# A change to a kernel

A Trainium2 kernel in raw Bass. Each change is traced through the code before it is run; then its result is given, and at the end why.

## The inputs

The reference program's inputs, by name, type and shape:

~~~text
x: float32 [16, 256, 512]
ctx_512: float32 [16, 256, 128]
L0_attn_Wq: float32 [3, 512, 512]
L0_attn_Wk: float32 [3, 512, 512]
L0_attn_Wv: float32 [3, 512, 512]
L0_attn_fc_w: float32 [512, 512]
L0_attn_fc_b: float32 [512]
L0_xattn_Wq: float32 [512, 512]
L0_xattn_Wkv_expand: float32 [1024, 128]
L0_xattn_Wout: float32 [512, 512]
L0_ffn_gate_w: float32 [64, 512]
L0_ffn_w_gate: float32 [64, 512, 352]
L0_ffn_w_up: float32 [64, 512, 352]
L0_ffn_w_down: float32 [64, 352, 512]
L0_ffn_sh_gate: float32 [704, 512]
L0_ffn_sh_up: float32 [704, 512]
L0_ffn_sh_down: float32 [512, 704]
~~~

## The kernel

This version passes the check below. Parts that the changes do not touch are left out, as marked.

~~~python
import math
from contextlib import ExitStack
import concourse.bass as bass
from concourse import mybir
F32 = mybir.dt.float32
F16 = mybir.dt.float16
U32 = mybir.dt.uint32
ALU = mybir.AluOpType
ACT = mybir.ActivationFunctionType
AX = mybir.AxisListType
P = 128
B, N, E = 16, 256, 512
T = B * N
H = 3
NH, HD, L = 16, 32, 128
NX, F, TOPK, CAP = 64, 352, 6, 128
FS = 2 * F
EC = E // P
NB = N // P
FC = 3
F_START = [0, P, F - P]
SC6 = 6
S_START = [0, P, 2 * P, 3 * P, 4 * P, FS - P]
EPS = 1e-5
W_SCALE = 64.0
SLOTS = NX * CAP
DUMMY = T
NO_SLOT = 16384.0
PASSES = [(0, 0), (0, 1), (1, 0)]
class Memory:
    def __init__(self, nc, stack):
        self.nc, self.stack = nc, stack
    def sb(self, name, shape, dt):
        return self.stack.enter_context(self.nc.sbuf_tensor(name, shape, dt))
    def ps(self, name, shape, dt):
        return self.stack.enter_context(self.nc.psum_tensor(name, shape, dt))
    def sem(self, name):
        return self.nc.alloc_semaphore(name)
def own_wait(eng, taken):
    eng.sem_inc(taken, 1)
def inverse_root(dve, link, out, variance, tmp):
    v, bits, t = tmp[:, 0], tmp[:, 1], tmp[:, 2]
    link(dve.tensor_scalar(v, variance, EPS, None, ALU.add))
    link(dve.tensor_scalar(bits.bitcast(U32), v.bitcast(U32), 1, None, ALU.logical_shift_right))
    link(dve.tensor_scalar(out.bitcast(U32), bits.bitcast(U32), -1.0, float(0x5F3759DF), ALU.mult, ALU.add))
    for _ in range(3):
        link(dve.tensor_tensor(t, out, out, ALU.mult))
        link(dve.scalar_tensor_tensor(t, t, -0.5, v, ALU.mult, ALU.mult))
        link(dve.scalar_tensor_tensor(out, t, 1.5, out, ALU.add, ALU.mult))
def build(nc, x, xT, ctxT, wq, wk, wv, fcT, fcb, xwqT, wkvT, woutT, gateT, w_gate, w_up, w_down,
          sgT, suT, sdT, out):
    x2_d = nc.dram_tensor("x2_rows", (T + CAP, E), F32).ap()
    x2T_d = nc.dram_tensor("x2_transposed", (T // P, P, 2 * EC * P), F16).ap()
    table_d = nc.dram_tensor("slot_table", (SLOTS, 2), U32).ap()
    moe_d = nc.dram_tensor("expert_sums", (T + CAP, E), F32).ap()
    with ExitStack() as outer:
# ... lines 57 to 64 left out
        with ExitStack() as s:
            mem = Memory(nc, s)
            w = dict(
                A=mem.sb("A_split", [P, 2, H, EC, E], F16),
                M=mem.sb("M_split", [P, 2, H, EC, E], F16),
# ... lines 70 to 86 left out
            with ExitStack() as t:
                attend(nc, Memory(nc, t), ident, w, z_cols, x, xT, ctxT, x2_d, x2T_d, table_d, moe_d)
        with ExitStack() as s:
            experts(nc, Memory(nc, s), ident, z, w_gate, w_up, w_down, x2_d, x2T_d, table_d, moe_d, stage,
                    sgT, suT, sdT)
        with ExitStack() as s:
            finish(nc, Memory(nc, s), moe_d, z, out)
def prepare(nc, mem, ident, w, z_cols, wq, wk, wv, fcT, fcb, xwqT, wkvT, woutT, gateT):
    NSTAGE = 4
# ... lines 96 to 105 left out
    def rows(a):
        return a.rearrange("(c p) n -> p c n", p=P)
# ... lines 108 to 117 left out
    def operands_split(kind, h):
        return 2 + 3 * h if kind == "M" else 4 + 3 * h
# ... lines 120 to 127 left out
    def at(n):
        src, dst, cols = items[n]
        st = stage[:, n % NSTAGE, 0:cols]
        return st.rearrange("p (c n) -> p c n", c=src.shape[1]), dst
    with nc.Block() as block:
        @block.sync
        def _(sp):
            for n in range(len(items)):
                if n >= NSTAGE:
                    sp.wait_ge(low, n - NSTAGE + 1)
                sp.dma_start(at(n)[0], items[n][0]).then_inc(staged[n % NSTAGE], 16)
            sp.dma_start(w["bias"][:, :], fcb.rearrange("(a n) -> a n", a=1).broadcast_to([P, E]))\
              .then_inc(bias_in, 16)
            sp.wait_ge(bias_in, 16)
# ... lines 142 to 145 left out
            def then_wait(ins):
                ins.then_inc(step, 1)
                done[0] += 1
                pool.wait_ge(step, done[0])
# ... lines 150 to 166 left out
            pool.iota(w["iota"][:, :], pattern=[[1, NX]], base=0, channel_multiplier=0,
                      allow_small_or_imprecise_dtypes=True).then_inc(const, 1)
            pool.iota(w["first"][:, :], pattern=[[CAP, NX]], base=0, channel_multiplier=0,
                      allow_small_or_imprecise_dtypes=True).then_inc(const, 1)
            pool.iota(w["token"][:, :], pattern=[[P, NB]], base=0, channel_multiplier=1,
                      allow_small_or_imprecise_dtypes=True).then_inc(const, 1)
            then_wait(pool.iota(empty_id[:, :], pattern=[[0, NX]], base=DUMMY, channel_multiplier=1,
                                allow_small_or_imprecise_dtypes=True))
            then_wait(pool.memset(w["empty"][:, :, :].bitcast(F32), 0.0))
            pool.tensor_copy(w["empty"][:, :, 0], empty_id[:, :]).then_inc(const, 1)
            pool.wait_ge(const, 9)
        @block.scalar
        def _(act):
            def split(n):
                act.wait_ge(staged[n % NSTAGE], 16 * (n // NSTAGE + 1))
                src, dst = at(n)
                act.activation(dst(0), src, ACT.Copy, scale=W_SCALE).then_inc(high, 1)
            n = 0
            for j, (kind, h, c) in enumerate(folds):
                while n < min(len(items), operands_split(kind, h) + (c + 1) // 2):
                    split(n)
                    n += 1
                act.wait_ge(folded, j + 1)
                act.activation(w[kind][:, 0, h, c, :], bank[j % 4][:, :], ACT.Copy,
                               scale=1.0 / W_SCALE ** 2).then_inc(fold_high, 1)
            while n < len(items):
                split(n)
                n += 1
            act.wait_ge(high, len(items))
            act.wait_ge(fold_high, len(folds))
        @block.vector
        def _(dve):
            def split(n):
                dve.wait_ge(high, n + 1)
                src, dst = at(n)
                dve.scalar_tensor_tensor(dst(1), src, W_SCALE, dst(0), ALU.mult, ALU.subtract)\
                   .then_inc(low, 1)
            n = 0
            for j, (kind, h, c) in enumerate(folds):
                while n < min(len(items), operands_split(kind, h) + (c + 1) // 2):
                    split(n)
                    n += 1
                dve.wait_ge(fold_high, j + 1)
                dve.scalar_tensor_tensor(w[kind][:, 1, h, c, :], bank[j % 4][:, :], 1.0 / W_SCALE ** 2,
                                         w[kind][:, 0, h, c, :], ALU.mult, ALU.subtract)\
                   .then_inc(fold_low, 1)
            while n < len(items):
                split(n)
                n += 1
            dve.wait_ge(low, len(items))
            dve.wait_ge(fold_low, len(folds))
        @block.tensor
        def _(pe):
            for j, (kind, h, c) in enumerate(folds):
                pe.wait_ge(low, operands_split(kind, h))
                if j >= 4:
                    pe.wait_ge(fold_low, j - 3)
                left = (vs if kind == "M" else qs)
                right = fs if kind == "M" else ks
                k = 0
                for d in range(EC):
                    for a, b in PASSES:
                        moving = right[:, b, d, :] if kind == "M" else right[:, b, h, d, :]
                        last = pe.matmul(bank[j % 4][:, :], left[:, a, h, d, c * P:(c + 1) * P], moving,
                                         start=(k == 0), stop=(k == 3 * EC - 1))
                        k += 1
                last.then_inc(folded, 1)
BODY = [
    ("Y", 0, 0), ("Y", 0, 1), ("V", 0, 0), ("V", 0, 1), ("T", 0, 0), ("T", 1, 0), ("K", 0, 0),
    ("K", 1, 0), ("TX", 0, 0), ("TX", 1, 0), ("Q", 0, 0), ("Q", 1, 0), ("R", 0, 0), ("C", 0, 0),
    ("C", 1, 0), ("CT", 0, 0), ("M", 0, 0), ("S", 0, 0), ("S", 0, 1), ("M", 1, 0), ("S1", 0, 0),
    ("Y", 1, 0), ("M", 2, 0), ("Y", 1, 1), ("M", 3, 0), ("V", 1, 0), ("S2", 0, 0), ("S", 1, 0),
    ("S", 1, 1), ("S1", 1, 0), ("V", 1, 1), ("MT", 0, 0), ("MT", 1, 0), ("RM", 0, 0), ("S2", 1, 0),
    ("Y", 2, 0), ("ST", 0, 0), ("Y", 2, 1), ("P", 0, 0), ("ST", 1, 0), ("RS", 0, 0), ("P", 1, 0),
    ("V", 2, 0), ("AV", 0, 0), ("ST", 2, 0), ("OM", 0, 0), ("S", 2, 0), ("S", 2, 1), ("S1", 2, 0),
    ("P", 2, 0), ("AV", 1, 0), ("ST", 3, 0), ("OM", 1, 0), ("V", 2, 1), ("S2", 2, 0), ("P", 3, 0),
    ("AV", 2, 0), ("OM", 2, 0), ("O", 0, 0), ("AV", 3, 0), ("OM", 3, 0), ("O", 1, 0), ("OUT", 0, 0),
    ("OUT", 1, 0), ("LN", 0, 0),
]
A_STEPS = {"Y", "V", "S", "S1", "S2", "O"}
X_READER = [s for s in BODY if s[0] in ("Y", "V", "S")][-1]
C_STEPS = {"TX", "R", "RM", "CT", "RS"}
RING_STEPS = {"Y", "V", "S", "O", "T", "Q", "K", "C", "MT", "AV", "OUT", "TX", "R", "CT"}
SPLIT_STEPS = {"Y", "V", "T", "Q", "K", "C", "TX"}
RING = 4
RING_A, RING_B, RING_C = 20, 16, 4
LINKS_A, LINKS_B, LINKS_C, LINKS_LN = 6, 4, 12, 14
def done_before(i, per_a, per_b=0, per_c=0):
    if isinstance(i, int):
        return per_a * min(i, B) + per_b * min(max(i - 1, 0), B) + per_c * min(max(i - 2, 0), B)
    return i * (per_a + per_b + per_c) - (per_b + 2 * per_c)
def attend(nc, mem, ident, w, spare, x, xT, ctxT, x2_d, x2T_d, table_d, moe_d):
    x_in = mem.sb("x_in", [P, NB, E], F32)
    xT_in = mem.sb("xT_in", [P, EC, N], F32)
    c_in = mem.sb("ctx_in", [P, N], F32)
    xb = mem.sb("x_plus_bias", [P, NB, E], F32)
    xs = mem.sb("xT_split", [P, 2, EC, N], F16)
    cs = mem.sb("ctx_split", [P, 2, N], F16)
    e32 = mem.sb("exp_scores", [P, NB, N], F32)
    ws = mem.sb("weights_split", [P, 2, H, NB, N], F16)
    srow = mem.sb("score_rows", [P, NB, 4], F32)
    pre = mem.sb("pre_norm", [P, NB, E], F32)
    stats = mem.sb("stats", [P, 2 * NB, 6], F32)
    mv = mem.sb("mean_var", [P, 2 * NB, 2], F32)
    rstd = mem.sb("rstd", [P, 2 * NB], F32)
    root_tmp = mem.sb("root_tmp", [P, 3, 2 * NB], F32)
    x1 = mem.sb("x1", [P, NB, E], F32)
    x1s = mem.sb("x1T_split", [P, 2, EC, N], F16)
    q = mem.sb("q_split", [P, 2, EC, N], F16)
    k = mem.sb("k_split", [P, 2, EC, N], F16)
    cv = mem.sb("cv_split", [P, 2, NB, E], F16)
    mx = mem.sb("maxima", [P, NB, P], F32)
    mT = mem.sb("maxima_T", [P, N], F16)
    at_col = [0]
    def spare_cols(n):
        at_col[0] += n
        return spare[:, at_col[0] - n:at_col[0]]
    p32 = spare_cols(2 * 4 * (N + P)).rearrange("p (s r n) -> p s r n", s=2, r=4)
    ps = spare_cols(2 * 4 * (N + P)).bitcast(F16).rearrange("p (s a r n) -> p s a r n", s=2, a=2, r=4)
    v = spare_cols(H * NB * E).bitcast(F16).rearrange("p (a h t n) -> p a h t n", a=2, h=H, t=NB)
    os_ = spare_cols(EC * N).bitcast(F16).rearrange("p (a c n) -> p a c n", a=2, c=EC)
    x2s = spare_cols(NB * EC * P).bitcast(F16).rearrange("p (t a c n) -> p t a c n", t=NB, a=2, c=EC)
    hot = spare_cols(NB * TOPK * NX).rearrange("p (t k n) -> p t k n", t=NB, k=TOPK)
    hit = spare_cols(NB * TOPK * NX).rearrange("p (t k n) -> p t k n", t=NB, k=TOPK)
    y = spare_cols(EC * N).bitcast(F16).rearrange("p (a c n) -> p a c n", a=2, c=EC)
    pre2 = spare_cols(NB * E).rearrange("p (t n) -> p t n", t=NB)
    x2 = spare_cols(NB * E).rearrange("p (t n) -> p t n", t=NB)
    rden = mem.sb("inv_denominator", [P, N], F32)
    o32 = mem.sb("cross_out", [P, 2, N], F32)
    lg = mem.sb("logits", [P, NB, NX], F32)
    ex = mem.sb("exp_logits", [P, NB, NX], F32)
    top = mem.sb("top8", [P, NB, 8], F32)
    topi = mem.sb("top8_index", [P, NB, 8], U32)
    topf = mem.sb("top8_index_float", [P, NB, 8], F32)
    etop = mem.sb("exp_top8", [P, NB, 8], F32)
    rrow = mem.sb("router_rows", [P, NB, 4], F32)
    chosen = mem.sb("chosen", [P, NB, NX], F16)
    total = mem.sb("chosen_before", [P, NX], F16)
    over = mem.sb("over_capacity", [P, NB, NX], F32)
    slot = mem.sb("slots", [P, NB, NX], F32)
    slotk = mem.sb("slot_of_choice", [P, NB, TOPK], F32)
    sloti = mem.sb("slot_of_choice_int", [P, NB, TOPK], U32)
    rec = mem.sb("table_records", [P, NB, TOPK, 2], U32)
    bank = [mem.ps(f"ring{n}", [P, 512], F32) for n in range(RING)]
    quad = mem.ps("quad", [P, 4, 512], F32)
    xT_loaded, ctx_loaded, x_loaded = mem.sem("xT_loaded"), mem.sem("ctx_loaded"), mem.sem("x_loaded")
# ... lines 313 to 315 left out
    free = mem.sem("ring_free")
    smax = mem.sem("score_max")
    sexp = mem.sem("score_exp")
    whigh = mem.sem("attention_weight_high")
    wready = mem.sem("attention_weights_ready")
# ... lines 321 to 332 left out
    chosen_ready = mem.sem("chosen_ready")
    rec_ready = mem.sem("records_ready")
    scattered = mem.sem("records_scattered")
    rec_used = mem.sem("records_used")
    dve_step = mem.sem("dve_step")
    xfer = mem.sem("pool_high_half")
    taken = mem.sem("waits_taken")
    FULL = lambda steps: {s: n for n, s in enumerate(x for x in steps if x[0] in RING_STEPS)}
    SPLIT = lambda steps: {s: n for n, s in enumerate(x for x in steps if x[0] in SPLIT_STEPS)}
    class Body:
        def __init__(self, i):
            self.i = i
            self.a = not (isinstance(i, int) and i >= B)
            self.b = not (isinstance(i, int) and not 1 <= i <= B)
            self.c = not (isinstance(i, int) and i < 2)
            self.steps = [s for s in BODY if
                          (self.a if s[0] in A_STEPS else self.c if s[0] in C_STEPS else
                           self.a or self.b if s[0] == "LN" else self.b)]
            self.ring, self.split = FULL(self.steps), SPLIT(self.steps)
        def is_(self, i):
            return isinstance(self.i, int) and self.i == i
        def job(self, *step):
            return done_before(self.i, RING_A, RING_B, RING_C) + (self.ring[step] + 1)
        def last_job(self, *step):
            steps = [s for s in BODY if s in FULL(BODY) and (s[0] in A_STEPS or not self.is_(1))]
            after = len(steps) - 1 - steps.index(step)
            return done_before(self.i, RING_A, RING_B, RING_C) - after
        def high(self, *step):
            return done_before(self.i, 12, 8, 2) + (self.split[step] + 1)
        def n(self, per_a, per_b, per_c, extra):
            return done_before(self.i, per_a, per_b, per_c) + extra
        def bank(self, *step):
            return bank[self.ring[step] % RING]
        def reuse(self, eng, *step):
            j = self.ring[step]
            if not (self.is_(0) and j < RING):
                eng.wait_ge(free, done_before(self.i, RING_A, RING_B, RING_C) + (j - RING + 1))
    def bodies(eng, emit):
        emit(Body(0))
        emit(Body(1))
        with eng.Fori(2, B) as i:
            emit(Body(i))
        emit(Body(B))
        emit(Body(B + 1))
    x_d = x.rearrange("(t p) e -> p t e", p=P)
    xT_d = xT.rearrange("(c p) t -> p c t", p=P)
    with nc.Block() as block:
        @block.sync
        def _(sp):
            def fills():
                sp.dma_start(table_d.rearrange("(e p) c -> p e c", p=CAP), w["empty"][:, :, :])\
                  .then_inc(slots_empty, 16)
                n = 0
                for r in range(0, T, 2 * P):
                    sp.dma_start(moe_d[r:r + 2 * P, :].rearrange("(p r) n -> p (r n)", r=2), w["zeros"][:, :])\
                      .then_inc(filled, 16)
                    n += 1
                for d in (moe_d, x2_d):
                    sp.dma_start(d[T:T + CAP, :], w["zeros"][:, 0:E]).then_inc(filled, 16)
                    n += 1
                return n
            filling = [0]
            def emit(b):
                i = b.i
                if b.a:
                    if not b.is_(0):
                        sp.wait_ge(xT_split, b.n(1, 0, 0, 0))
                    sp.dma_start(xT_in[:, :, :], xT_d[:, :, bass.ds(i * N, N)]).then_inc(xT_loaded, 16)
                if b.b:
                    if not b.is_(1):
                        sp.wait_ge(ctx_split_, b.n(0, 1, 0, 0))
                    sp.dma_start(c_in[:, :], ctxT[:, bass.ds((i - 1) * N, N)]).then_inc(ctx_loaded, 16)
                if b.a:
                    if not b.is_(0):
                        sp.wait_ge(xb_ready, b.n(1, 0, 0, 0))
                    sp.dma_start(x_in[:, :, :], x_d[:, bass.ds(i * NB, NB), :]).then_inc(x_loaded, 16)
                if b.c:
                    sp.wait_ge(ln2, b.n(0, 0, 1, 1))
                    sp.dma_start(x2_d[bass.ds((i - 2) * N, N), :].rearrange("(t p) e -> p t e", p=P),
                                 x2[:, :, :]).then_inc(x2_stored, 16)
                    sp.wait_ge(free, b.job("TX", 1, 0))
                    sp.dma_start(x2T_d[bass.ds((i - 2) * NB, NB), :, :].rearrange("t p n -> p t n"),
                                 x2s[:, :, :, :, :].rearrange("p t a c n -> p t (a c n)"))\
                      .then_inc(x2T_stored, 16)
                if b.is_(0):
                    filling[0] = fills()
            sp.sem_inc(x2_stored, 1)
            sp.sem_inc(x2T_stored, 1)
            bodies(sp, emit)
            sp.wait_ge(x2_stored, 16 * B + 1)
            sp.wait_ge(x2T_stored, 16 * B + 1)
            sp.wait_ge(filled, 16 * filling[0])
        @block.gpsimd
        def _(pool):
            def emit(b):
                if b.a:
                    pool.wait_ge(xT_loaded, b.n(16, 0, 0, 16))
                    if not b.is_(0):
                        pool.wait_ge(full, b.last_job(*X_READER))
                    own_wait(pool, taken)
                    pool.tensor_copy(xs[:, 0, :, :], xT_in[:, :, :]).then_inc(xfer, 1)
                    pool.wait_ge(xfer, b.n(1, 1, 0, 1))
                    pool.tensor_tensor(xs[:, 1, :, :], xT_in[:, :, :], xs[:, 0, :, :], ALU.subtract)\
                        .then_inc(xT_split, 1)
                if b.b:
                    pool.wait_ge(ctx_loaded, b.n(0, 16, 0, 16))
                    if not b.is_(1):
                        pool.wait_ge(full, b.last_job("C", 1, 0))
                    own_wait(pool, taken)
                    pool.tensor_copy(cs[:, 0, :], c_in[:, :]).then_inc(xfer, 1)
                    pool.wait_ge(xfer, b.n(1, 1, 0, 2 if b.a else 1))
                    pool.tensor_tensor(cs[:, 1, :], c_in[:, :], cs[:, 0, :], ALU.subtract)\
                        .then_inc(ctx_split_, 1)
                if b.a:
                    pool.wait_ge(x_loaded, b.n(16, 0, 0, 16))
                    if not b.is_(0):
                        pool.wait_ge(ln1, b.n(1, 0, 0, 0))
                    for t in range(NB):
                        last = pool.tensor_tensor(xb[:, t, :], x_in[:, t, :], w["bias"][:, :], ALU.add)
                    last.then_inc(xb_ready, 1)
                if b.b:
                    for g in range(EC):
                        pool.wait_ge(pexp, b.n(0, 4, 0, g + 1))
                        own_wait(pool, taken)
                        pool.affine_select(
                            out=p32[:, g % 2, :, 0:2 * P], in_=p32[:, g % 2, :, 0:2 * P],
                            compare_op=ALU.is_ge, fill=0.0, base=0, pattern=[[0, 4], [0, 2], [1, P]],
                            channel_multiplier=-1).then_inc(pmask, 1)
                if b.c:
                    pool.wait_ge(rec_ready, b.n(0, 0, 1, 1))
                    own_wait(pool, taken)
                    for tb in range(NB):
                        for c in range(TOPK):
                            pool.indirect_dma_start(
                                table_d, bass.IndirectOffsetOnAxis(ap=sloti[:, tb, c:c + 1], axis=0),
                                rec[:, tb, c, :], None, bounds_check=SLOTS - 1, oob_is_err=False)\
                                .then_inc(scattered, 16)
                if b.is_(0):
                    pool.wait_ge(slots_empty, 16)
                    pool.sem_inc(rec_used, 1)
                if b.c:
                    pool.wait_ge(scattered, 16 * NB * TOPK * b.n(0, 0, 1, 1))
                    pool.sem_inc(rec_used, 1)
            bodies(pool, emit)
            pool.wait_ge(scattered, 16 * NB * TOPK * B)
        @block.tensor
        def _(pe):
            def product(out_, left, right, chunks, inc=None):
                n = 0
                for c in range(chunks):
                    for a, b in PASSES:
                        last = pe.matmul(out_, left(a, c), right(b, c), start=(n == 0),
                                         stop=(n == 3 * chunks - 1))
                        n += 1
                return last
            def emit(b):
                for s in b.steps:
                    name, g, h = s
                    if s in b.ring:
                        b.reuse(pe, *s)
                        o = b.bank(*s)
                    if name == "Y":
                        if h == 0 and g == 0:
                            pe.wait_ge(xT_split, b.n(1, 0, 0, 1))
                        for l in range(2):
                            f = 2 * h + l
                            last = product(o[:, l * N:(l + 1) * N],
                                           lambda a, c: w["A"][:, a, g, c, f * P:(f + 1) * P],
                                           lambda a, c: xs[:, a, c, :], EC)
                    elif name == "V":
                        last = product(o[:, :], lambda a, c: xs[:, a, c, h * P:(h + 1) * P],
                                       lambda a, c: w["M"][:, a, g, c, :], EC)
                    elif name == "S":
                        pe.wait_ge(free, b.job("Y", g, 1))
                        last = product(o[:, 0:N], lambda a, c: xs[:, a, c, h * P:(h + 1) * P],
                                       lambda a, c: y[:, a, c, :], EC)
                    elif name == "O":
                        pe.wait_ge(free, b.job("V", H - 1, 1))
                        pe.wait_ge(wready, b.n(H, 0, 0, H))
                        last = product(o[:, :],
                                       lambda a, c: ws[:, a, c // NB, c % NB, g * P:(g + 1) * P],
                                       lambda a, c: v[:, a, c // NB, c % NB, :], H * NB)
                    elif name in ("T", "TX"):
                        src = x1 if name == "T" else x2
                        pe.wait_ge(ln1 if name == "T" else ln2, b.n(0, 1, 0, 1) if name == "T" else b.n(0, 0, 1, 1))
                        for l in range(2):
                            for t in range(NB):
                                last = pe.transpose(o[:, (l * NB + t) * P:(l * NB + t + 1) * P],
                                                    src[:, t, (2 * g + l) * P:(2 * g + l + 1) * P],
                                                    ident[:, :])
                    elif name == "Q":
                        pe.wait_ge(free, b.job("T", 1, 0))
                        for l in range(2):
                            d = 2 * g + l
                            last = product(o[:, l * N:(l + 1) * N],
                                           lambda a, c: w["xwq"][:, a, c, d * P:(d + 1) * P],
                                           lambda a, c: x1s[:, a, c, :], EC)
                    elif name == "K":
                        if g == 0:
                            pe.wait_ge(ctx_split_, b.n(0, 1, 0, 1))
                        for l in range(2):
                            d = 2 * g + l
                            last = product(o[:, l * N:(l + 1) * N],
                                           lambda a, c: w["wkv"][:, a, d * P:(d + 1) * P],
                                           lambda a, c: cs[:, a, :], 1)
                    elif name == "C":
                        last = product(o[:, :], lambda a, c: cs[:, a, g * P:(g + 1) * P],
                                       lambda a, c: w["wkv"][:, a, E:2 * E], 1)
                    elif name == "M":
# ... lines 542 to 553 left out
                        last.then_inc(quad_full, 1)
                    elif name == "MT":
                        pe.wait_ge(quad_max, b.n(0, 4, 0, 4))
                        last = pe.transpose(o[:, 0:P], mx[:, g, :], ident[:, :])
                    elif name == "ST":
                        if g == 0:
                            pe.wait_ge(free, b.job("MT", 1, 0))
                        else:
                            pe.wait_ge(pexp, b.n(0, 4, 0, g))
                        for lo, hi, k0, q0 in ((0, P, P, P), (P, P + N, 0, 0)):
                            for n, (a, c) in enumerate(PASSES):
                                for r in range(4):
                                    rows = slice(32 * r, 32 * r + 32)
                                    pe.matmul(quad[:, r, lo:hi], k[rows, a, g, k0:k0 + P],
                                              q[rows, c, g, q0:N], start=(n == 0), stop=False)
                            for r in range(4):
                                rows = slice(32 * r, 32 * r + 32)
                                last = pe.matmul(quad[:, r, lo:hi], w["pick"][rows, g, :],
                                                 mT[rows, q0:N], start=False, stop=True)
                        last.then_inc(quad_full, 1)
                    elif name == "AV":
                        pe.wait_ge(pready, b.n(0, 4, 0, g + 1))
                        if g == 0:
# ... lines 577 to 601 left out
                    elif name == "R":
                        pe.wait_ge(free, b.job("TX", 1, 0))
                        for t in range(NB):
                            last = product(o[:, t * NX:(t + 1) * NX],
                                           lambda a, c: x2s[:, t, a, c, :],
                                           lambda a, c: w["gate"][:, a, c, :], EC)
                    elif name == "CT":
                        pe.wait_ge(chosen_ready, b.n(0, 0, 1, 1))
                        pe.matmul(o[:, 0:NX], w["before"][:, :], chosen[:, 0, :], start=True, stop=False)
                        pe.matmul(o[:, 0:NX], w["ones"][:, :], total[:, :], start=False, stop=True)
                        pe.matmul(o[:, NX:2 * NX], w["before"][:, :], chosen[:, 1, :], start=True, stop=False)
                        pe.matmul(o[:, NX:2 * NX], w["ones"][:, :], total[:, :], start=False, stop=False)
                        last = pe.matmul(o[:, NX:2 * NX], w["ones"][:, :], chosen[:, 0, :], start=False, stop=True)
                    if s in b.ring:
                        last.then_inc(full, 1)
# ... lines 617 to 633 left out
        SC = 1.0 / math.sqrt(E)
        @block.scalar
        def _(act):
            def emit(b):
                for s in b.steps:
# ... lines 639 to 645 left out
                    elif name == "S":
# ... lines 647 to 649 left out
                        act.activation(e32[:, h, :], b.bank(*s)[:, 0:N], ACT.Exp, scale=SC,
                                       bias=srow[:, h, 1:2], accum_out=srow[:, h, 2:3]).then_inc(sexp, 1)
                    elif name == "S1":
                        for t in range(NB):
                            act.wait_ge(free, b.job("S", g, t))
                            act.activation(ws[:, 0, g, t, :], e32[:, t, :], ACT.Copy,
                                           scale=srow[:, t, 3:4]).then_inc(whigh, 1)
                    elif name == "ST":
                        act.wait_ge(quad_full, b.n(0, 8, 0, 4 + g + 1))
                        if not (b.is_(1) and g < 2):
                            act.wait_ge(pready, b.n(0, 4, 0, g - 1))
                        act.activation(p32[:, g % 2, :, :], quad[:, :, 0:N + P], ACT.Exp).then_inc(pexp, 1)
                    elif name == "P":
                        act.wait_ge(pmask, b.n(0, 4, 0, g + 1))
                        if g >= 2:
                            act.wait_ge(full, b.job("AV", g - 2, 0))
                        act.activation(ps[:, g % 2, 0, :, :], p32[:, g % 2, :, :], ACT.Copy).then_inc(phigh, 1)
                    elif name == "OM":
                        act.wait_ge(free, b.job("AV", g, 0))
                        act.activation(os_[:, 0, g, :], o32[:, g % 2, :], ACT.Copy).then_inc(ohigh, 1)
                    elif name == "RM":
                        act.wait_ge(rmax, b.n(0, 0, 1, 1))
                        for t in range(NB):
# ... lines 673 to 678 left out
        def _(dve):
# ... lines 680 to 683 left out
            def emit(b):
                links[0] = 0
                def link(ins):
                    ins.then_inc(dve_step, 1)
                    links[0] += 1
                    dve.wait_ge(dve_step, done_before(b.i, LINKS_A, LINKS_B, LINKS_C) + b.i * LINKS_LN + (1 + links[0]))
                def norm(parts):
# ... lines 691 to 693 left out
                    link(last)
                    own_wait(dve, taken)
                    for n, _, _ in rows:
                        last = dve.bn_aggr(mv[:, n, :], stats[:, n, :])
# ... lines 698 to 704 left out
                for s in b.steps:
                    name, g, h = s
                    o = b.bank(*s) if s in b.ring else None
                    if s in b.split:
                        dve.wait_ge(high, b.high(*s))
# ... lines 710 to 718 left out
                    elif name == "S":
                        dve.wait_ge(full, b.job(*s))
                        link(dve.reduce_max(srow[:, h, 0:1], o[:, 0:N], axis=AX.X))
                        dve.tensor_scalar(srow[:, h, 1:2], srow[:, h, 0:1], -SC, None, ALU.mult)\
                           .then_inc(smax, 1)
                    elif name == "S1":
                        for t in range(NB):
                            dve.wait_ge(sexp, b.n(2 * H, 0, 0, 2 * g + t + 1))
                            dve.reciprocal(srow[:, t, 3:4], srow[:, t, 2:3]).then_inc(free, 1)
                    elif name == "S2":
                        dve.wait_ge(whigh, b.n(2 * H, 0, 0, 2 * g + 2))
                        for t in range(NB):
# ... lines 731 to 749 left out
                    elif name == "M":
                        dve.wait_ge(quad_full, b.n(0, 8, 0, g + 1))
                        own_wait(dve, taken)
                        for qb, lo, n in ((0, 0, P), (1, P, N)):
                            for r in range(4):
# ... lines 755 to 758 left out
                        last.then_inc(quad_max, 1)
                    elif name == "MT":
                        dve.wait_ge(full, b.job(*s))
                        dve.tensor_copy(mT[:, g * P:(g + 1) * P], o[:, 0:P]).then_inc(free, 1)
                    elif name == "P":
                        dve.wait_ge(phigh, b.n(0, 4, 0, g + 1))
                        dve.tensor_tensor(ps[:, g % 2, 1, :, :], p32[:, g % 2, :, :], ps[:, g % 2, 0, :, :],
                                          ALU.subtract).then_inc(pready, 1)
                    elif name == "AV":
                        dve.wait_ge(full, b.job(*s))
                        link(dve.reciprocal(rden[:, :], o[:, N:2 * N]))
                        dve.tensor_tensor(o32[:, g % 2, :], o[:, 0:N], rden[:, :], ALU.mult)\
                           .then_inc(free, 1)
                    elif name == "OM":
                        dve.wait_ge(ohigh, b.n(0, 4, 0, g + 1))
                        dve.tensor_tensor(os_[:, 1, g, :], o32[:, g % 2, :], os_[:, 0, g, :], ALU.subtract)\
# ... lines 775 to 779 left out
                    elif name == "R":
# ... lines 781 to 783 left out
                        dve.wait_ge(free, b.job(*s))
                        own_wait(dve, taken)
                        for t in range(NB):
                            last = dve.max(top[:, t, :], lg[:, t, :])
                        link(last)
                        dve.tensor_scalar(rrow[:, :, 0:1], top[:, :, 0:1], -1.0 / W_SCALE, None, ALU.mult)\
                           .then_inc(rmax, 1)
                        for t in range(NB):
# ... lines 792 to 794 left out
                        for t in range(NB):
                            last = dve.tensor_tensor(
                                hot[:, t, :, :], w["iota"][:, :].unsqueeze(1).to_broadcast([P, TOPK, NX]),
                                topf[:, t, 0:TOPK].unsqueeze(2).to_broadcast([P, TOPK, NX]), ALU.is_equal)
                        link(last)
                        for t in range(NB):
                            with nc.allow_low_precision(reason="the sum is 0 or 1"):
                                last = dve.tensor_reduce(
                                    chosen[:, t, :], hot[:, t, :, :].rearrange("p k e -> p e k"),
                                    axis=AX.X, op=ALU.add)
                        last.then_inc(chosen_ready, 1)
                    elif name == "RM":
                        dve.wait_ge(rec_used, b.n(0, 0, 1, 1))
                        dve.wait_ge(rexp, b.n(0, 0, 2 * NB, 2 * NB))
                        link(dve.reciprocal(rrow[:, :, 2:3], rrow[:, :, 1:2]))
                        for t in range(NB):
                            dve.tensor_scalar(rec[:, t, :, 1].bitcast(F32), etop[:, t, 0:TOPK], rrow[:, t, 2:3],
                                              1.0 / W_SCALE, ALU.mult, ALU.mult)
                            last = dve.tensor_copy(rec[:, t, :, 0], w["token"][:, t:t + 1].to_broadcast([P, TOPK]))
                        link(last)
                        link(dve.tensor_scalar(w["token"][:, :], w["token"][:, :], float(N), None, ALU.add))
                    elif name == "CT":
                        dve.wait_ge(full, b.job(*s))
                        count = o[:, 0:NB * NX].rearrange("p (t n) -> p t n", t=NB)
# ... lines 819 to 823 left out
                        link(dve.tensor_tensor(total[:, :], total[:, :], chosen[:, 1, :], ALU.add))
                    elif name == "RS":
                        dve.wait_ge(free, b.job("CT", 0, 0))
                        link(dve.tensor_tensor(slot[:, :, :], slot[:, :, :], over[:, :, :], ALU.add))
                        for t in range(NB):
                            last = dve.tensor_tensor(hit[:, t, :, :], hot[:, t, :, :],
                                                     slot[:, t, :].unsqueeze(1).to_broadcast([P, TOPK, NX]),
                                                     ALU.mult)
                        link(last)
                        link(dve.tensor_reduce(slotk[:, :, :], hit[:, :, :, :], axis=AX.X, op=ALU.add))
                        dve.tensor_copy(sloti[:, :, :], slotk[:, :, :]).then_inc(rec_ready, 1)
                assert links[0] == LINKS_A * b.a + LINKS_B * b.b + LINKS_C * b.c + LINKS_LN * (b.a or b.b)
            bodies(dve, emit)
MOE = [
# ... lines 838 to 841 left out
MOE_JOBS = {s: n for n, s in enumerate(x for x in MOE if not x[0].startswith("W"))}
MOE_BANK = [n % 8 for n in range(16)] + [3]
MOE_SPLITS = [s for s in MOE if s[0] in ("X", "HT", "SHT")]
MOE_GATES = [s for s in MOE if s[0] in ("G", "SG")]
MOE_UPS = [s for s in MOE if s[0] in ("U", "SU")]
MOE_WEIGHTS = [s for s in MOE if s[0].startswith("W")]
def experts(nc, mem, ident, z, w_gate, w_up, w_down, x2_d, x2T_d, table_d, moe_d, shared_stage,
            sgT, suT, sdT):
    BODIES = T // P
    NJ = len(MOE_JOBS)
    HALF = FS // 2
    assert NX == 2 * BODIES and HALF <= 512 and len(MOE_BANK) == NJ
    shared = dict(SG=mem.sb("shared_gate", [P, 2, EC, FS], F16), SU=mem.sb("shared_up", [P, 2, EC, FS], F16),
                  SD=mem.sb("shared_down", [P, 2, SC6, E], F16))
    wf = dict(WG=mem.sb("gate_in", [P, 2, EC * F], F32), WU=mem.sb("up_in", [P, 2, EC * F], F32),
              WD=mem.sb("down_in", [P, 2, FC * E], F32))
    wh = dict(WG=mem.sb("w_gate_split", [P, 2, 2, EC * F], F16), WU=mem.sb("w_up_split", [P, 2, 2, EC * F], F16),
              WD=mem.sb("w_down_split", [P, 2, 2, FC * E], F16))
# ... lines 860 to 887 left out
    added = mem.sem("expert_added")
    taken = mem.sem("waits_taken_3")
    def count(order, i, step):
        return i * len(order) + (order.index(step) + 1)
    def job(i, *step):
        return i * NJ + (MOE_JOBS[step] + 1)
    def bank_of(step):
        return banks[MOE_BANK[MOE_JOBS[step]]]
    def reuse(eng, i, step, first):
        j = MOE_JOBS[step]
        earlier = [n for n in range(j) if MOE_BANK[n] == MOE_BANK[j]]
        if earlier:
            eng.wait_ge(free, i * NJ + (earlier[-1] + 1))
        elif not first:
            before = max(n for n in range(NJ) if MOE_BANK[n] == MOE_BANK[j])
            eng.wait_ge(free, i * NJ + (before + 1 - NJ))
    def bodies(eng, emit):
        emit(0, True)
        with eng.Fori(1, BODIES) as i:
            emit(i, False)
    with nc.Block() as block:
        @block.sync
        def _(sp):
            sp.dma_start(records[:, :, :], table_d.rearrange("(e p) c -> p e c", p=CAP)).then_inc(records_in, 16)
            def emit(i, first):
                if first:
# ... lines 914 to 916 left out
                for s in range(2):
# ... lines 918 to 924 left out
                    for k, a in (("WG", w_gate), ("WU", w_up)):
                        if not first:
                            sp.wait_ge(w_low, count(MOE_WEIGHTS, i - 1, (k, s)))
                        sp.dma_start(wf[k][:, s, :],
                                     a[bass.ds(e, 1), :, :].rearrange("o (p c) f -> p (o c f)", c=EC))\
                          .then_inc(w_in[k, s], 16)
                    if s == 0:
                        if not first:
                            sp.wait_ge(full, job(i - 1, "SU", 1))
                        sp.dma_start(x2t[:, :, :, :].rearrange("p a c n -> p (a c n)"),
                                     x2T_d[bass.ds(i, 1), :, :].rearrange("o p n -> p (o n)")).then_inc(x2t_in, 16)
                    if first:
                        sp.wait_ge(zero_rows, 1)
# ... lines 938 to 940 left out
                    sp.dma_start(down[:, 0:FC - 1, :],
                                 w_down[bass.ds(e, 1), 0:(FC - 1) * P, :].rearrange("o (c p) n -> p (o c) n", p=P))\
                      .then_inc(w_in["WD", s], 16)
                    sp.dma_start(down[FC * P - F:P, FC - 1, :],
                                 w_down[bass.ds(e, 1), (FC - 1) * P:F, :].rearrange("o p n -> p (o n)"))\
                      .then_inc(w_in["WD", s], 16)
                if not first:
                    sp.wait_ge(free, job(i - 1, "SD", 0))
                sp.dma_start(x2n[:, :], x2_d[bass.ds(i * P, P), :]).then_inc(x2n_in, 16)
            bodies(sp, emit)
        @block.gpsimd
        def _(pool):
            def gather(i, first):
                for s in range(2):
                    if not first:
                        pool.wait_ge(gathered[s], 16 * i)
                        pool.wait_ge(full, job(i - 1, "X", s))
                        own_wait(pool, taken)
                    pool.tensor_copy(gi[:, s, :], records[:, bass.ds(2 * i + s, 1), 0]).then_inc(index_ready, 1)
                    pool.wait_ge(index_ready, (4 * i - 2 if not first else 0) + (s + 1))
                    own_wait(pool, taken)
                    pool.indirect_dma_start(xg[:, s, :], None, x2_d,
                                            bass.IndirectOffsetOnAxis(ap=gi[:, s, :], axis=0),
                                            bounds_check=T + CAP - 1).then_inc(gathered[s], 16)
            def add(i, first, gathers_after):
                for s in range(2):
                    pool.wait_ge(free, job(i, "D", s))
                    if not (first and s == 0):
                        pool.wait_ge(added, 32 * i + 16 * s)
                    own_wait(pool, taken)
                    pool.tensor_copy(si[:, s, :], records[:, bass.ds(2 * i + s, 1), 0]).then_inc(index_ready, 1)
                    pool.wait_ge(index_ready, 4 * i + (2 + gathers_after + s + 1))
                    own_wait(pool, taken)
                    pool.indirect_dma_start(moe_d, bass.IndirectOffsetOnAxis(ap=si[:, s, :], axis=0),
                                            d32[:, s, :], None, bounds_check=T + CAP - 1,
                                            compute_op=ALU.add).then_inc(added, 16)
            pool.wait_ge(records_in, 16)
            gather(0, True)
            gather(1, False)
            add(0, True, 2)
            with pool.Fori(2, BODIES) as i:
                gather(i, False)
                add(i - 1, False, 2)
            add(BODIES - 1, False, 0)
            pool.wait_ge(added, 32 * BODIES)
        @block.tensor
        def _(pe):
            def product(out_, left, right, chunks):
                n = 0
                for c in range(chunks):
                    for a, b in PASSES:
                        last = pe.matmul(out_, left(a, c), right(b, c), start=(n == 0),
                                         stop=(n == 3 * chunks - 1))
                        n += 1
                return last
# ... lines 996 to 1044 left out
        def halves(step):
            name, s = step
            if name == "X":
                return EC * P, lambda a: xgs[:, s, a, :, :].rearrange("p c n -> p (c n)")
            if name == "HT":
                return FC * P, lambda a: hs[:, s, a, :, :].rearrange("p f n -> p (f n)")
            return FC * P, lambda a: shs[:, a, FC * s:FC * (s + 1), :].rearrange("p f n -> p (f n)")
        def silu_of(name, s):
            return silu32[:, s, :] if name in ("G", "U") else ssilu32[:, s * HALF:(s + 1) * HALF]
        @block.scalar
        def _(act):
            def split_shared(name):
                act.activation(shared[name][:, 0, :, :].rearrange("p c n -> p (c n)"),
                               shared_stage[name], ACT.Copy, scale=W_SCALE).then_inc(shared_high, 1)
# ... lines 1059 to 1088 left out
        def _(dve):
# ... lines 1090 to 1093 left out
            def split_shared(n, name):
                dve.wait_ge(shared_high, n + 1)
                dve.scalar_tensor_tensor(shared[name][:, 1, :, :].rearrange("p c n -> p (c n)"),
                                         shared_stage[name], W_SCALE,
                                         shared[name][:, 0, :, :].rearrange("p c n -> p (c n)"),
                                         ALU.mult, ALU.subtract).then_inc(shared_low, 1)
            split_shared(0, "SG")
            dve.wait_ge(records_in, 16)
            def emit(i, first):
                for step in MOE:
# ... lines 1104 to 1128 left out
                    elif name == "D":
# ... lines 1130 to 1132 left out
                        dve.tensor_scalar(d32[:, s, :], bank_of(step)[:, :],
                                          records[:, bass.ds(2 * i + s, 1), 1].bitcast(F32), None, ALU.mult)\
                           .then_inc(free, 1)
                    elif name == "SD":
                        dve.wait_ge(full, job(i, *step))
                        dve.wait_ge(x2n_in, 16 * i + 16)
                        dve.scalar_tensor_tensor(z[:, bass.ds(i, 1), :].rearrange("p o n -> p (o n)"),
                                                 bank_of(step)[:, :], 1.0 / W_SCALE, x2n[:, :],
                                                 ALU.mult, ALU.add).then_inc(free, 1)
            bodies(dve, emit)
def finish(nc, mem, moe_d, z, out):
    R = 4
    TILES = T // (P * R)
# ... lines 1146 to 1156 left out
    def rows(d, n):
        return d[n * P * R:(n + 1) * P * R, :].rearrange("(r p) n -> p r n", r=R)
    with nc.Block() as block:
        @block.sync
        def _(sp):
            for n in range(TILES):
                if n >= 2:
                    sp.wait_ge(summed, n - 1)
                sp.dma_start(a[:, n % 2], rows(moe_d, n)).then_inc(loaded[n % 2], 16)
# ... lines 1166 to 1168 left out
            def link(ins):
                ins.then_inc(step, 1)
                links[0] += 1
                dve.wait_ge(step, links[0])
# ... lines 1173 to 1204 left out
def kernel(x, ctx_512, L0_attn_Wq, L0_attn_Wk, L0_attn_Wv, L0_attn_fc_w, L0_attn_fc_b, L0_xattn_Wq,
# ... lines 1206 to 1210 left out
    def rows(a):
        return np.ascontiguousarray(a)
# ... lines 1213 to 1222 left out
    }
    nc = bacc.Bacc("TRN2", target_bir_lowering=False, num_devices=1)
    args = [nc.dram_tensor(f"in_{k}", a.shape, mybir.dt.from_np(a.dtype), kind="ExternalInput").ap()
            for k, a in arrays.items()]
    out = nc.dram_tensor("out_rows_dram", (T, E), F32, kind="ExternalOutput").ap()
# ... lines 1228 to 1231 left out
~~~

## The check

Each version is built for the chip and then run in the instruction-level simulator with its race detector on. The run must end, and the outputs must be finite and agree with the reference within bounds. A version can fail by a data race, a semaphore race, a deadlock, NaN or inf, wrong values, a read of memory that it has not written, or a refusal by the build. The simulator fills memory that was never written with NaN and refuses most reads of bytes that still belong to an earlier tile.

## Change 1, to the kernel above

~~~diff
--- before.py
+++ after.py
@@ -234,10 +234,10 @@
 BODY = [
     ("Y", 0, 0), ("Y", 0, 1), ("V", 0, 0), ("V", 0, 1), ("T", 0, 0), ("T", 1, 0), ("K", 0, 0),
     ("K", 1, 0), ("TX", 0, 0), ("TX", 1, 0), ("Q", 0, 0), ("Q", 1, 0), ("R", 0, 0), ("C", 0, 0),
-    ("C", 1, 0), ("CT", 0, 0), ("M", 0, 0), ("S", 0, 0), ("S", 0, 1), ("M", 1, 0), ("S1", 0, 0),
+    ("C", 1, 0), ("M", 0, 0), ("S", 0, 0), ("S", 0, 1), ("M", 1, 0), ("CT", 0, 0), ("S1", 0, 0),
     ("Y", 1, 0), ("M", 2, 0), ("Y", 1, 1), ("M", 3, 0), ("V", 1, 0), ("S2", 0, 0), ("S", 1, 0),
-    ("S", 1, 1), ("S1", 1, 0), ("V", 1, 1), ("MT", 0, 0), ("MT", 1, 0), ("RM", 0, 0), ("S2", 1, 0),
-    ("Y", 2, 0), ("ST", 0, 0), ("Y", 2, 1), ("P", 0, 0), ("ST", 1, 0), ("RS", 0, 0), ("P", 1, 0),
+    ("S", 1, 1), ("S1", 1, 0), ("V", 1, 1), ("MT", 0, 0), ("MT", 1, 0), ("RM", 0, 0), ("RS", 0, 0),
+    ("Y", 2, 0), ("ST", 0, 0), ("S2", 1, 0), ("Y", 2, 1), ("P", 0, 0), ("ST", 1, 0), ("P", 1, 0),
     ("V", 2, 0), ("AV", 0, 0), ("ST", 2, 0), ("OM", 0, 0), ("S", 2, 0), ("S", 2, 1), ("S1", 2, 0),
     ("P", 2, 0), ("AV", 1, 0), ("ST", 3, 0), ("OM", 1, 0), ("V", 2, 1), ("S2", 2, 0), ("P", 3, 0),
     ("AV", 2, 0), ("OM", 2, 0), ("O", 0, 0), ("AV", 3, 0), ("OM", 3, 0), ("O", 1, 0), ("OUT", 0, 0),
@@ -450,6 +450,15 @@
                     for t in range(NB):
                         last = pool.tensor_tensor(xb[:, t, :], x_in[:, t, :], w["bias"][:, :], ALU.add)
                     last.then_inc(xb_ready, 1)
+                def scatter(first, end):
+                    if first == 0:
+                        pool.wait_ge(rec_ready, b.n(0, 0, 1, 1))
+                        own_wait(pool, taken)
+                    for tb, c in [(tb, c) for tb in range(NB) for c in range(TOPK)][first:end]:
+                        pool.indirect_dma_start(
+                            table_d, bass.IndirectOffsetOnAxis(ap=sloti[:, tb, c:c + 1], axis=0),
+                            rec[:, tb, c, :], None, bounds_check=SLOTS - 1, oob_is_err=False)\
+                            .then_inc(scattered, 16)
                 if b.b:
                     for g in range(EC):
                         pool.wait_ge(pexp, b.n(0, 4, 0, g + 1))
@@ -458,15 +467,10 @@
                             out=p32[:, g % 2, :, 0:2 * P], in_=p32[:, g % 2, :, 0:2 * P],
                             compare_op=ALU.is_ge, fill=0.0, base=0, pattern=[[0, 4], [0, 2], [1, P]],
                             channel_multiplier=-1).then_inc(pmask, 1)
-                if b.c:
-                    pool.wait_ge(rec_ready, b.n(0, 0, 1, 1))
-                    own_wait(pool, taken)
-                    for tb in range(NB):
-                        for c in range(TOPK):
-                            pool.indirect_dma_start(
-                                table_d, bass.IndirectOffsetOnAxis(ap=sloti[:, tb, c:c + 1], axis=0),
-                                rec[:, tb, c, :], None, bounds_check=SLOTS - 1, oob_is_err=False)\
-                                .then_inc(scattered, 16)
+                        if b.c:
+                            scatter(g * NB * TOPK // EC, (g + 1) * NB * TOPK // EC)
+                elif b.c:
+                    scatter(0, NB * TOPK)
                 if b.is_(0):
                     pool.wait_ge(slots_empty, 16)
                     pool.sem_inc(rec_used, 1)
~~~

### Trace

1. Hunks in order.
 - BODY, first row changed: `("CT", 0, 0)` moves from just after `("C", 1, 0)` to between `("M", 1, 0)` and `("S1", 0, 0)`. It touches ring numbering, `bank[]`, and the semaphores `full` and `free`.
 - BODY, second part: `("RS", 0, 0)` moves up to follow `("RM", 0, 0)`, and `("S2", 1, 0)` moves to after `("ST", 0, 0)`. It touches DVE order, `slot`, `hit`, `sloti`, `rec_ready`, `ws`, `wready`.
 - Pool, new `scatter(first, end)`: the same indirect DMA on `table_d`, `sloti`, `rec`, semaphore `scattered`.
 - Pool, old block removed: the twelve DMAs are issued three per `g` in the `b.b` loop, or all at once when only `b.c` holds.

2. Scatter counts. `NB * TOPK // EC` is 12 // 4 = 3. The trips are g=0: 0..3, g=1: 3..6, g=2: 6..9, g=3: 9..12. In body B+1, `b.b` is false and `scatter(0, 12)` runs. Twelve DMAs per c body still match `16 * NB * TOPK * b.n(0, 0, 1, 1)`. The removed `rec_ready` wait and `own_wait` return when `first == 0`, ahead of all twelve. Operands are unchanged. This closes on `if first == 0:`.

3. Can the Pool wait form a cycle? Pool in body i gives pmask for g=0, then waits `rec_ready`. DVE gives that in RS. RS waits `free` for CT, and RM before it waits `rec_used` and `rexp`. `rec_used` for body i comes from Pool in body i-1 (or from body 0's `pool.sem_inc(rec_used, 1)` for body 2). DVE reaches P(0,0) only after RS in the new BODY, so nothing RS needs comes from Pool's later pmask. MT, earlier than RS on DVE, needs only PE. No cycle is seen here.

4. Are `rec` and `sloti` overwritten while a scatter reads them? RM of body i+1 waits `dve.wait_ge(rec_used, b.n(0, 0, 1, 1))`, and Pool adds to it only after the full `scattered` count. RS writes `sloti` after RM on the same engine, so the wait covers it too. RS still follows RM and its three links. `hot` is written in R and read in RS in the same DVE stream. `LINKS_C` counts links, not positions. Closed.

5. S2(1,0) now comes after DVE's Y(2,0) handling and RS. Its wait `whigh >= b.n(2 * H, 0, 0, 2 * g + 2)` is met by ACT's S1(1,0), which precedes it in BODY. O waits `wready` at the full count. S(2,*) on DVE still follows S2(1,0), so ACT can still get whatever it needs before overwriting `e32`. ACT's wait there lies in left-out lines of emit; the DVE-side order of S2(1,0) before S(2,0) is kept.

6. Ring numbering with all of a, b, c active. In BODY order: Y00 0, Y01 1, V00 2, V01 3, T0 4, T1 5, K0 6, K1 7, TX0 8, TX1 9, Q0 10, Q1 11, R 12, C0 13, C1 14. Before the change: CT 15, S00 16, S01 17. After it: S00 15, S01 16, CT 17. Then Y10 18 and Y11 19 in both. With base D = `done_before(...)`, the new jobs are S00 = D+16, S01 = D+17, CT = D+18.

7. Which instruction adds to `free` for each? One counter serves all ring jobs, so increments must come in job order. S does not release in its own step: on DVE it ends with `.then_inc(smax, 1)`, and the release is in S1, `dve.reciprocal(srow[:, t, 3:4], srow[:, t, 2:3]).then_inc(free, 1)`. The release for CT is in left-out lines of emit. RS needs `dve.wait_ge(free, b.job("CT", 0, 0))`, and the printed CT step reads `count` from the bank on DVE, with the release among the lines between that read and the `total` link. Whichever engine performs it, it belongs to step CT, which now precedes S1(0,0) in `for s in b.steps`. Is there a ring release between S and S1 anywhere in the old BODY? Old S00, S01, M10, S1: M is not in RING_STEPS. S(1,*) and S(2,*) are directly followed by their S1. So the old order never had one.

8. Run body 2, the first with `self.c` true. After C1 is released, `free` = D+15. DVE passes S00 and S01 (reduce_max, smax), M10, then CT: `free` becomes D+16. Only then does DVE reach S1: reciprocal t=0 gives D+17, reciprocal t=1 gives D+18.
 ACT in S1(0,0) does `act.wait_ge(free, b.job("S", g, t))`, that is D+16 for t=0. CT's release meets it, with no reciprocal done. ACT then reads `scale=srow[:, 0, 3:4]` while DVE writes those bytes. For t=1 the wait is D+17, met by reciprocal t=0, and ACT reads `srow[:, 1, 3:4]` while reciprocal t=1 writes it.

9. Does another wait order these? DVE's S1 waits `sexp`, which ACT's exponentials give earlier; that orders the exponential before the reciprocal, not the reciprocal before ACT's copy. `whigh` runs from ACT to DVE in S2, after the read. Engines order only through semaphores, so the read and write are unordered. The slot holds an older reciprocal from a previous body, so a stale read is finite.

10. Second place of the same slip: PE for Y(1,1), ring 19, uses bank 3, which S00 (15) used. `reuse` waits D + 19 - 3 = D+16, again met by CT before S1's `sexp` wait shows that ACT has read S00's bank. PE could write the bank while ACT's Exp reads it. V(1,0), ring 20, waits D+17 for S01's bank 0. That is met by reciprocal t=0, which has waited only for the first `sexp`, so ACT's second Exp is likewise not covered. The Trainium skill's PSUM page says the hardware does not arbitrate such accesses to one bank and quadrant.

11. Is this a semaphore race instead? If CT is released on DVE, increments D+16, D+17, D+18 come in program order of one engine, so the wait value is met by a fixed increment, just the wrong one. No wait is left unreachable, since three increments still arrive. Bodies 0 and 1 lack CT and stay clean. In body B+1 there is no S.

12. Weighing: the scatter split, RS and S2 moves close. The moved CT breaks the job order of `free` in every body from 2 to B-1, on every schedule. The forecast is that ACT's read of `srow[:, 0, 3:4]` against DVE's reciprocal is reported first as unordered, with the reuse of S00's bank by Y(1,1) as a second site. Wrong values would be the later consequence.

Verdict before the run: it fails with a data race (chance of passing: 4 in 100).

### Result

The version failed with a data race.

~~~text
RaceCondition: Single-core race (core 0)
READ(exp_scores) without proper synchronization with prior op WRITE(exp_scores) which is Activation instruction #121, but this READ is only synchronized with Activation instructions through #120.
Prior Instruction I-3878 : ACT Activation wait:S[attention_weights_ready]>=R[Activation_tmp_3875] out=[dt.float32@exp_scores_set:[[512, 128], [1, 256]], dt.float32@score_rows_set+2:[[8, 128], [1, 1]]] in=[dt.float32@ring3_set:[[512, 128], [1, 256]], dt.float32@score_rows_set+1:[[8, 128], [1, 1]], 0.044194173824159216, 0] func=ActivationFunctionType.Exp  update:S[score_exp]++1
Current Instruction I-3887 : ACT Activation wait:S[ring_free]>=R[Activation_tmp_3884] out=[dt.float16@weights_split_set:[[3072, 128], [1, 256]]] in=[dt.float32@exp_scores_set:[[512, 128], [1, 256]], 0, dt.float32@score_rows_set+3:[[8, 128], [1, 1]], 0] func=ActivationFunctionType.Copy  update:S[attention_weight_high]++1
~~~

## Trying a fix

Step 8 already found it: CT's increment meets ACT's D+16 wait in S1. I-3878 is S(0,0)'s Exp writing `exp_scores` from `ring3` (Activation #121); I-3887 is S1's Copy for t=0, ordered only through #120. Releases must follow job order, so CT belongs after S1(0,0).

~~~diff
--- before.py
+++ after.py
@@ -235,5 +235,5 @@
     ("Y", 0, 0), ("Y", 0, 1), ("V", 0, 0), ("V", 0, 1), ("T", 0, 0), ("T", 1, 0), ("K", 0, 0),
     ("K", 1, 0), ("TX", 0, 0), ("TX", 1, 0), ("Q", 0, 0), ("Q", 1, 0), ("R", 0, 0), ("C", 0, 0),
-    ("C", 1, 0), ("M", 0, 0), ("S", 0, 0), ("S", 0, 1), ("M", 1, 0), ("CT", 0, 0), ("S1", 0, 0),
+    ("C", 1, 0), ("M", 0, 0), ("S", 0, 0), ("S", 0, 1), ("M", 1, 0), ("S1", 0, 0), ("CT", 0, 0),
     ("Y", 1, 0), ("M", 2, 0), ("Y", 1, 1), ("M", 3, 0), ("V", 1, 0), ("S2", 0, 0), ("S", 1, 0),
     ("S", 1, 1), ("S1", 1, 0), ("V", 1, 1), ("MT", 0, 0), ("MT", 1, 0), ("RM", 0, 0), ("RS", 0, 0),
~~~

DVE now releases S(0,0), S(0,1) and CT as D+16, D+17 and D+18, which restores S1's waits and the bank reuse by Y(1,1) and V(1,0). S1 is not in RING_STEPS, so ring numbers and PE's order stay as they are. CT still precedes RS, and no count changes. The remaining risk lies in left-out CT or RM lines, or in a fault of the split scatter that this race hid; neither looks likely. Chance of passing: 88 in 100.

The patched version passed the check.

The run confirms that the detector now finds no fault in the changed kernel; it was not run on a chip. The patch cures the fault, because both reciprocals release before CT. It gives up CT's place ahead of S1, so DVE's CT work also comes after both `sexp` waits. That CT releases on DVE rests on left-out lines. The scatter split and the RS and S2 moves passed only together with the patch. The printed lines show no other place to mend.

## Why change 1 failed

The rule comes from the code: each wait on `free` takes a BODY position for a count, so releases must come in ring order. The message shows that ACT's own program order does not count: the same wait must also cover its own Exp write, through the reciprocal's wait for `sexp`. Before the change CT had ring 15, ahead of both S jobs.

A chip could be harmed (not run): the copy may use a stale `srow[:, 0, 3:4]`, since by the Trainium skill's overview engines synchronize only through semaphores.

The trace in hindsight. The verdict was right. Steps 6 to 8 decided it. Step 12 is false where it says "ACT's read of `srow[:, 0, 3:4]` against DVE's reciprocal is reported first": the message names ACT's Exp write of `exp_scores` against ACT's copy, behind the same wait. Step 9 asked only about the reciprocal and missed that the wait also covered the Exp write. Step 7 rested on left-out lines for CT's release; the message and the passing run fit it.

The bank reuse in step 10 recounts correctly (rings 19 and 20 wait for D+16 and D+17). For Y(1,1) it is likely real, but the run stopped earlier and did not show it; the patched version lacks it, since both reciprocals now release before CT. For V(1,0) step 10 likely claims too much: on PE, M(3,0) comes before it and reuses `quad`, so its wait (in left-out lines) presumably covers DVE's M(2,0), which follows both reciprocals and so both `sexp` waits.

To carry over. When a step is moved in an order list that numbers jobs on one shared counter, check that every job's release still comes in list order, above all for jobs released in a later step. For each wait on that count, list everything the intended increment had itself waited for, the waiting engine's own earlier writes included.
